# First full AdaLN block in raw Bass: chunked multi-head retention, group norm, gating, and int8-style FFN across five hand-synchronised engines

A Trainium2 kernel in raw Bass, reviewed for correctness before it was run.

## The reference

~~~python
import numpy as np
import jax
import jax.numpy as jnp
def _softmax(x, axis=-1):
    return jax.nn.softmax(x, axis=axis)
def _gelu(x):
    return jax.nn.gelu(x, approximate=True)
def _silu(x):
    return jax.nn.silu(x)
def _sigmoid(x):
    return jax.nn.sigmoid(x)
def _layernorm(x, axis=-1, eps=1e-05):
    m = jnp.mean(x, axis=axis, keepdims=True)
    v = jnp.var(x, axis=axis, keepdims=True)
    return (x - m) / jnp.sqrt(v + eps)
def _scatter_add(tgt, idx, src, axis=0):
    return tgt.at[idx].add(src)
def _segment_sum(src, seg, n):
    return jax.ops.segment_sum(src, seg, n)
kernel_name = 'mk_adaln_d1_jaxref_r8_967b26'
def setup_inputs(seed: int=0):
    np.random.seed(seed)
    _w = jnp.asarray
    def _L0_attn_setup():
        import jax, jax.numpy as jnp
        import numpy as np
        B, T, C = (2, 256, 128)
        NHEADS = 16
        HEAD_DIM = C // NHEADS
        THETA = 10000.0
        SCALE_BASE = 512.0
        GN_EPS = 1e-05
        def _rotate_half(x):
            x1 = x[..., 0::2]
            x2 = x[..., 1::2]
            return jnp.stack([-x2, x1], axis=-1).reshape(x.shape)
        def _rope_xpos(q, k, T):
            d = q.shape[-1]
            half = jnp.arange(0, d, 2, dtype=jnp.float32)
            inv_freq = 1.0 / THETA ** (half / d)
            t = jnp.arange(T, dtype=jnp.float32)
            freqs = t[:, None] * inv_freq[None, :]
            freqs = jnp.repeat(freqs, 2, axis=-1)
            scale_vec = (half + 0.4 * d) / (1.4 * d)
            power = (t - T // 2) / SCALE_BASE
            scale = scale_vec[None, :] ** power[:, None]
            scale = jnp.repeat(scale, 2, axis=-1)
            cos, sin = (jnp.cos(freqs), jnp.sin(freqs))
            q = q * (cos * scale) + _rotate_half(q) * (sin * scale)
            k = k * (cos / scale) + _rotate_half(k) * (sin / scale)
            return (q, k)
        def _decay_mask(T):
            gamma = 1.0 - 2.0 ** (-5.0 - jnp.arange(NHEADS, dtype=jnp.float32))
            idx = jnp.arange(T)
            diff = idx[:, None] - idx[None, :]
            causal = diff >= 0
            expn = jnp.where(causal, diff, 0).astype(jnp.float32)
            return jnp.where(causal[None], gamma[:, None, None] ** expn[None], 0.0)
        key = jax.random.key(seed)
        ks = jax.random.split(key, 4)
        s = 0.02
        return {'x': jax.random.normal(ks[0], (B, T, C), jnp.float32), 'w_qkv': jax.random.normal(ks[1], (3 * C, C), jnp.float32) * s, 'w_gated': jax.random.normal(ks[2], (C, C), jnp.float32) * s, 'w_proj': jax.random.normal(ks[3], (C, C), jnp.float32) * s, 'gn_weight': jnp.ones((C,), jnp.float32), 'gn_bias': jnp.zeros((C,), jnp.float32)}
    _L0_attn_in = _L0_attn_setup()
    def _L0_ffn_setup():
        import jax, jax.numpy as jnp
        import numpy as np
        B, S, IN, OUT = (4, 1024, 128, 128)
        EPS = 1e-06
        def _xla_quantized_matmul(x2d, weight_q, weight_scale):
            amax = jnp.max(jnp.abs(x2d), axis=-1, keepdims=True)
            x_scale = jnp.maximum(amax, EPS) / 127.0
            x_q = jnp.clip(jnp.round(x2d / x_scale), -128, 127).astype(jnp.int8)
            acc = jax.lax.dot_general(x_q, weight_q, (((1,), (1,)), ((), ())), preferred_element_type=jnp.int32)
            return acc.astype(jnp.float32) * x_scale * weight_scale[None, :]
        key = jax.random.key(seed)
        k1, k2, k3, k4 = jax.random.split(key, 4)
        x = jax.random.normal(k1, (B, S, IN), dtype=jnp.float32)
        weight_q = jax.random.randint(k2, (OUT, IN), -128, 128, dtype=jnp.int32).astype(jnp.int8)
        weight_scale = jax.random.uniform(k3, (OUT,), dtype=jnp.float32, minval=0.001, maxval=0.01)
        bias = jax.random.normal(k4, (OUT,), dtype=jnp.float32) * 0.01
        return {'x': x, 'weight_q': weight_q, 'weight_scale': weight_scale, 'bias': bias}
    _L0_ffn_in = _L0_ffn_setup()
    _L0_c = _w((lambda *s: np.random.randn(*s).astype(np.float32) * 0.05)(1, 128))
    _L0_wmod = _w((lambda *s: np.random.randn(*s).astype(np.float32) * 0.05)(128, 6 * 128) * 128 ** (-0.5))
    _d = {'L0_attn_x': _L0_attn_in['x'], 'L0_attn_w_qkv': _L0_attn_in['w_qkv'], 'L0_attn_w_gated': _L0_attn_in['w_gated'], 'L0_attn_w_proj': _L0_attn_in['w_proj'], 'L0_attn_gn_weight': _L0_attn_in['gn_weight'], 'L0_attn_gn_bias': _L0_attn_in['gn_bias'], 'L0_ffn_weight_q': _L0_ffn_in['weight_q'], 'L0_ffn_weight_scale': _L0_ffn_in['weight_scale'], 'L0_ffn_bias': _L0_ffn_in['bias'], 'L0_c': _L0_c, 'L0_wmod': _L0_wmod}
    _x0 = _d['L0_attn_x']
    _d['L0_attn_x'] = jax.random.normal(jax.random.fold_in(jax.random.key(seed), 1), (1, 2048, 128), dtype=_x0.dtype)
    del _x0
    return _d
def reference(L0_attn_x, L0_attn_w_qkv, L0_attn_w_gated, L0_attn_w_proj, L0_attn_gn_weight, L0_attn_gn_bias, L0_ffn_weight_q, L0_ffn_weight_scale, L0_ffn_bias, L0_c, L0_wmod):
    def _L0_attn_ref(x, w_qkv, w_gated, w_proj, gn_weight, gn_bias):
        import jax, jax.numpy as jnp
        import numpy as np
        B, T, C = (2, 256, 128)
        NHEADS = 16
        HEAD_DIM = C // NHEADS
        THETA = 10000.0
        SCALE_BASE = 512.0
        GN_EPS = 1e-05
        def _rotate_half(x):
            x1 = x[..., 0::2]
            x2 = x[..., 1::2]
            return jnp.stack([-x2, x1], axis=-1).reshape(x.shape)
        def _rope_xpos(q, k, T):
            d = q.shape[-1]
            half = jnp.arange(0, d, 2, dtype=jnp.float32)
            inv_freq = 1.0 / THETA ** (half / d)
            t = jnp.arange(T, dtype=jnp.float32)
            freqs = t[:, None] * inv_freq[None, :]
            freqs = jnp.repeat(freqs, 2, axis=-1)
            scale_vec = (half + 0.4 * d) / (1.4 * d)
            power = (t - T // 2) / SCALE_BASE
            scale = scale_vec[None, :] ** power[:, None]
            scale = jnp.repeat(scale, 2, axis=-1)
            cos, sin = (jnp.cos(freqs), jnp.sin(freqs))
            q = q * (cos * scale) + _rotate_half(q) * (sin * scale)
            k = k * (cos / scale) + _rotate_half(k) * (sin / scale)
            return (q, k)
        def _decay_mask(T):
            gamma = 1.0 - 2.0 ** (-5.0 - jnp.arange(NHEADS, dtype=jnp.float32))
            idx = jnp.arange(T)
            diff = idx[:, None] - idx[None, :]
            causal = diff >= 0
            expn = jnp.where(causal, diff, 0).astype(jnp.float32)
            return jnp.where(causal[None], gamma[:, None, None] ** expn[None], 0.0)
        Bx, Tx, Cx = x.shape
        qkv = x @ w_qkv.T
        q, k, v = jnp.split(qkv, 3, axis=-1)
        def to_heads(u):
            return u.reshape(Bx, Tx, NHEADS, HEAD_DIM).transpose(0, 2, 1, 3)
        q, k, v = (to_heads(q), to_heads(k), to_heads(v))
        q, k = _rope_xpos(q, k, Tx)
        mask = _decay_mask(Tx)
        scores = jnp.einsum('bhtd,bhsd->bhts', q, k) * HEAD_DIM ** (-0.5)
        scores = scores * mask[None]
        y = jnp.einsum('bhts,bhsd->bhtd', scores, v)
        y = y.transpose(0, 2, 1, 3).reshape(Bx, Tx, Cx)
        yt = y.transpose(0, 2, 1).reshape(Bx, NHEADS, HEAD_DIM, Tx)
        mean = yt.mean(axis=(2, 3), keepdims=True)
        var = yt.var(axis=(2, 3), keepdims=True)
        yn = (yt - mean) / jnp.sqrt(var + GN_EPS)
        yn = yn.reshape(Bx, Cx, Tx)
        yn = yn * gn_weight[None, :, None] + gn_bias[None, :, None]
        yn = yn.transpose(0, 2, 1)
        out = jax.nn.silu(x @ w_gated.T) * yn
        return out @ w_proj.T
    def _L0_ffn_ref(x, weight_q, weight_scale, bias):
        import jax, jax.numpy as jnp
        import numpy as np
        B, S, IN, OUT = (4, 1024, 128, 128)
        EPS = 1e-06
        def _xla_quantized_matmul(x2d, weight_q, weight_scale):
            amax = jnp.max(jnp.abs(x2d), axis=-1, keepdims=True)
            x_scale = jnp.maximum(amax, EPS) / 127.0
            x_q = jnp.clip(jnp.round(x2d / x_scale), -128, 127).astype(jnp.int8)
            acc = jax.lax.dot_general(x_q, weight_q, (((1,), (1,)), ((), ())), preferred_element_type=jnp.int32)
            return acc.astype(jnp.float32) * x_scale * weight_scale[None, :]
        orig_shape = x.shape
        x2d = x.reshape(-1, orig_shape[-1])
        out = _xla_quantized_matmul(x2d, weight_q, weight_scale)
        out = out.reshape(*orig_shape[:-1], out.shape[-1])
        out = out + bias
        return out
    x = L0_attn_x
    mod = (_silu(L0_c) @ L0_wmod).reshape(L0_c.shape[0], 6, 1, -1)
    sa, ca, ga, sb, cb, gb = (mod[:, 0], mod[:, 1], mod[:, 2], mod[:, 3], mod[:, 4], mod[:, 5])
    ga = (2 * (ga >= 0) - 1) * jnp.maximum(jnp.abs(ga), 0.25)
    gb = (2 * (gb >= 0) - 1) * jnp.maximum(jnp.abs(gb), 0.25)
    h = _layernorm(x, axis=-1) * (1 + ca) + sa
    x = x + ga * _L0_attn_ref(h, L0_attn_w_qkv, L0_attn_w_gated, L0_attn_w_proj, L0_attn_gn_weight, L0_attn_gn_bias)
    h = _layernorm(x, axis=-1) * (1 + cb) + sb
    x = x + gb * _L0_ffn_ref(h, L0_ffn_weight_q, L0_ffn_weight_scale, L0_ffn_bias)
    return x
_drawn_inputs = setup_inputs
def setup_inputs(seed=0):
    import zlib
    import numpy as np
    out = dict(_drawn_inputs(seed))
    spreads = {'L0_attn_gn_weight': (1.0, 0.6), 'L0_attn_gn_bias': (0.0, 0.8)}
    factors = {'L0_attn_w_qkv': 6.682,
     'L0_attn_w_gated': 6.633,
     'L0_attn_w_proj': 6.669,
     'L0_ffn_bias': 38.667}
    for name, (base, spread) in spreads.items():
        noise = np.random.default_rng([zlib.crc32(name.encode()), seed]).standard_normal(out[name].shape)
        drawn = base * np.exp(spread * noise) if base else spread * noise
        out[name] = jnp.asarray(drawn.astype(out[name].dtype))
    for name, factor in factors.items():
        out[name] = (out[name] * factor).astype(out[name].dtype)
    return out
~~~

## The kernel

A first version; none has passed the check yet.

The kernel computes the whole block for 2048 tokens in four groups of 512. Retention is split into 32-token chunks: masked scores within a chunk, plus a decayed state carried between chunks by one VectorE scan per group. Heads and chunks are packed into shared matmuls through block-diagonal buffers (`QG`, `KX`, `VX`, `VB`). The FFN rounds activations with a magic constant and multiplies them by the gated weights split into three bf16 parts, and explicit semaphores let the five engines overlap.

~~~python
from contextlib import ExitStack
import numpy as np
import concourse.bass as bass
from concourse import mybir
F32 = mybir.dt.float32
BF16 = mybir.dt.bfloat16
I32 = mybir.dt.int32
ALU = mybir.AluOpType
ACT = mybir.ActivationFunctionType
AX = mybir.AxisListType
P = 128
T = 2048
C = 128
H, D = 16, 8
L = 32
NJ = P // L
NG = H // NJ
TILES = T // P
GT = 4
GROUPS = TILES // GT
GW = GT * P
NC = GW // L
SLOTS = NC + 1
LN_EPS = 1e-5
Q_EPS = 1e-6
Q_MAX = 127.0
ROUND = 12582912.0
WIDTHS = dict(ident=P, ropec=TILES * 2 * D, ropes=TILES * 2 * D, mask=P, qdec=L, vdec=H, jmask=NJ, kmask=L,
              decay=SLOTS, heads=P)
AT, _n = {}, 0
for _k, _w in WIDTHS.items():
    AT[_k] = (_n, _n + _w)
    _n += _w
CONSTS = _n
def constants():
    gamma = 1.0 - 2.0 ** (-5.0 - np.arange(H))
    half = np.arange(0, D, 2, dtype=np.float32)
    inv_freq = (np.float32(1.0) / np.float32(10000.0) ** (half / np.float32(D))).astype(np.float32)
    t = np.arange(T, dtype=np.float32)
    angle = (t[:, None] * inv_freq[None, :]).astype(np.float32).astype(np.float64)
    scale = ((half + 0.4 * D) / (1.4 * D))[None, :].astype(np.float64) ** ((t - T // 2) / 512.0)[:, None]
    cos, sin = np.cos(angle), np.sin(angle)
    def table(first, second):
        return np.concatenate([first, second], axis=1)
    ropec = np.stack([table(cos * scale, cos * scale), table(cos / scale, cos / scale)], axis=1)
    ropes = np.stack([table(-sin * scale, sin * scale), table(-sin / scale, sin / scale)], axis=1)
    by_tile = lambda a: a.reshape(TILES, P, 2 * D).transpose(1, 0, 2).reshape(P, TILES * 2 * D)
    p = np.arange(P)
    pos = np.arange(L)
    head_of = p // D
    j, s = p // L, p % L
    head = NJ * np.arange(NG)[None, :] + j[:, None]
    mask = (pos[None, None, :] >= s[:, None, None]) * gamma[head][:, :, None] ** (-float(L)) * D ** -0.5
    c = {
        "ident": np.eye(P),
        "ropec": by_tile(ropec),
        "ropes": by_tile(ropes),
        "mask": mask.reshape(P, P),
        "qdec": gamma[head_of][:, None] ** pos[None, :],
        "vdec": gamma[None, :] ** (L - p % L)[:, None],
        "jmask": (head_of % NJ)[:, None] == np.arange(NJ)[None, :],
        "kmask": ((head_of % NJ)[:, None] == (pos // D)[None, :]) * D ** -0.5,
        "decay": np.where(np.arange(SLOTS)[None, :] == 0, 0.0, gamma[head_of][:, None] ** float(L)),
        "heads": (head_of[:, None] == head_of[None, :]) / float(D),
    }
    return np.concatenate([np.asarray(c[k], np.float32) for k in WIDTHS], axis=1)
def build(nc, x, wqkv, wgate, wproj, gnw, gnb, wq8, wscale, fbias, cvec, wmod, consts, out):
    with ExitStack() as ctx:
        def sb(name, shape, dt=F32):
            return ctx.enter_context(nc.sbuf_tensor(name, shape, dt))
        def sem(name):
            return ctx.enter_context(nc.semaphore(name))
        X = sb("X", [P, TILES, C])
        K = sb("K", [P, CONSTS])
        Wqkv = sb("Wqkv", [C, 3 * C])
        Wg = sb("Wg", [C, C])
        Wp = sb("Wp", [C, C])
        Wmod = sb("Wmod", [C, 6 * C])
        Gn = sb("Gn", [C, 2])
        Cc = sb("Cc", [C, 1])
        W8 = sb("W8", [C, C], I32)
        Frow = sb("Frow", [P, 2, C])
        const = {k: K[:, a:b] for k, (a, b) in AT.items()}
        ones = sb("ones", [P, P])
        expo = sb("expo", [P, GT])
        silu_c = sb("silu_c", [C, 1])
        silu_b = sb("silu_b", [C, P])
        mcol = sb("mcol", [C, 2])
        mrow = sb("mrow", [P, 4, C])
        gate_abs = sb("gate_abs", [P, 2, C])
        gate_sgn = sb("gate_sgn", [P, 2, C])
        gate_big = sb("gate_big", [P, 2, C])
        gate = sb("gate", [P, 2, C])
        cb1 = sb("cb1", [P, C])
        WpG = sb("WpG", [C, C])
        gscale = sb("gscale", [P, C])
        gbias = sb("gbias", [P, C])
        wf0 = sb("wf0", [C, C])
        wf = sb("wf", [C, C])
        wf1 = sb("wf1", [C, C])
        wf2 = sb("wf2", [C, C])
        wpart = sb("wpart", [C, 3, C], BF16)
        st1 = sb("st1", [P, TILES, 6])
        mv1 = sb("mv1", [P, TILES, 2])
        ve1 = sb("ve1", [P, TILES])
        rs1 = sb("rs1", [P, TILES])
        XN = sb("XN", [P, 2, GT, C])
        HT = sb("HT", [C, 2, GW])
        SG = sb("SG", [C, T])
        T1 = sb("T1", [P, 2, 2 * C])
        T2 = sb("T2", [P, 2, 2 * C])
        QK = sb("QK", [P, 2, GT, 2 * C])
        VD = sb("VD", [P, 2, GT, C])
        QT = sb("QT", [C, 2, GW])
        QG = sb("QG", [C, 2, NG, GW])
        KX = sb("KX", [C, 2, NC, NJ, L])
        VX = sb("VX", [P, 2, NC, NG, L])
        VB = sb("VB", [P, 2, GT, NJ, C])
        AM = sb("AM", [P, 3, GW])
        KV = sb("KV", [C, 2, L, SLOTS])
        SC = sb("SC", [C, 2, L, SLOTS])
        DEC = sb("DEC", [C, L, SLOTS])
        Y = sb("Y", [C, T])
        gst = sb("gst", [C, GROUPS, 6])
        gmv = sb("gmv", [C, 2])
        ge2 = sb("ge2", [C, 2])
        ghead = sb("ghead", [C, 2])
        gsq = sb("gsq", [C, 1])
        gve = sb("gve", [C, 1])
        grs = sb("grs", [C, 1])
        gA = sb("gA", [C, 1])
        gmA = sb("gmA", [C, 1])
        gB = sb("gB", [C, 1])
        TY = sb("TY", [C, 2, GW])
        OT = sb("OT", [C, 2, GW])
        X2 = sb("X2", [P, 2, GT, C])
        XB = sb("XB", [P, 2, GT, C])
        st2 = sb("st2", [P, TILES, 6])
        mv2 = sb("mv2", [P, TILES, 2])
        ve2 = sb("ve2", [P, TILES])
        rs2 = sb("rs2", [P, TILES])
        Z = sb("Z", [P, 2, GT, C])
        ZC = sb("ZC", [P, 2, GT, C])
        H2 = sb("H2", [P, 2, GT, C])
        am = sb("am", [P, TILES])
        xs = sb("xs", [P, TILES])
        rx = sb("rx", [P, TILES])
        U = sb("U", [P, 2, GT, C])
        rbias = sb("rbias", [P, 2])
        XQ = sb("XQ", [C, 2, GW], BF16)
        OUT = sb("OUT", [P, 2, GT, C])
        pT = [ctx.enter_context(nc.psum_tensor(f"pT{i}", [P, GW], F32)) for i in range(2)]
        pQ = [ctx.enter_context(nc.psum_tensor(f"pQ{i}", [P, GW], F32)) for i in range(2)]
        pA = [ctx.enter_context(nc.psum_tensor(f"pA{i}", [P, GW], F32)) for i in range(2)]
        pY = ctx.enter_context(nc.psum_tensor("pY", [P, GW], F32))
        pS = ctx.enter_context(nc.psum_tensor("pS", [P, GW], F32))
        pF = [pQ[0], pQ[1]]
        pP = [pA[0], pA[1]]
        x_loaded = [sem(f"x_loaded{g}") for g in range(GROUPS)]
        consts_loaded = sem("consts_loaded")
        mod_loaded = sem("mod_loaded")
        weights_loaded = sem("weights_loaded")
        out_weights_loaded = sem("out_weights_loaded")
        dve_set = sem("dve_set")
        qg_zeroed, vb_zeroed, vx_zeroed = sem("qg_zeroed"), sem("vb_zeroed"), sem("vx_zeroed")
        silu_ready, silu_rows = sem("silu_ready"), sem("silu_rows")
        mod_psum, mcol_ready, mrow_ready = sem("mod_psum"), sem("mcol_ready"), sem("mrow_ready")
        mod_step = sem("mod_step")
        gates_ready = sem("gates_ready")
        ln1_stats, ln1_mv, ln1_ve, ln1_rstd = sem("ln1_stats"), sem("ln1_mv"), sem("ln1_ve"), sem("ln1_rstd")
        xn_ready, ht_psum, ht_ready = sem("xn_ready"), sem("ht_psum"), sem("ht_ready")
        qkv_psum, qkv_read = sem("qkv_psum"), sem("qkv_read")
        g_psum, g_ready = sem("g_psum"), sem("g_ready")
        rope_parts, qk_ready, vd_ready = sem("rope_parts"), sem("qk_ready"), sem("vd_ready")
        qt_psum, qt_ready, kt_psum, kx_ready = sem("qt_psum"), sem("qt_ready"), sem("kt_psum"), sem("kx_ready")
        qg_loaded = [sem("qg_loaded0"), sem("qg_loaded1")]
        vb_loaded = [sem("vb_loaded0"), sem("vb_loaded1")]
        vx_ready = sem("vx_ready")
        kv_psum, kv_ready, states_ready = sem("kv_psum"), sem("kv_ready"), sem("states_ready")
        a_psum, a_ready, y_partial = sem("a_psum"), sem("a_ready"), sem("y_partial")
        y_psum, y_ready, gn_stats = sem("y_psum"), sem("y_ready"), sem("gn_stats")
        gn_step, gn_psum, gn_ve, gn_rstd, gn_ready = (sem("gn_step"), sem("gn_psum"), sem("gn_ve"), sem("gn_rstd"),
                                                      sem("gn_ready"))
        ty_ready, ot_ready, proj_psum, x2_ready = sem("ty_ready"), sem("ot_ready"), sem("proj_psum"), sem("x2_ready")
        xb_ready = sem("xb_ready")
        ln2_stats, ln2_mv, ln2_ve, ln2_rstd = sem("ln2_stats"), sem("ln2_mv"), sem("ln2_ve"), sem("ln2_rstd")
        z_ready, zc_ready, h2_ready = sem("z_ready"), sem("zc_ready"), sem("h2_ready")
        amax_ready, xs_ready, rx_ready = sem("amax_ready"), sem("xs_ready"), sem("rx_ready")
        u_ready, u_psum, xq_ready = sem("u_ready"), sem("u_psum"), sem("xq_ready")
        ffn_psum, out_ready = sem("ffn_psum"), sem("out_ready")
        out_stored = [sem("out_stored0"), sem("out_stored1")]
        x_tiles = x.rearrange("(n p) c -> p n c", p=P)
        out_tiles = out.rearrange("(n p) c -> p n c", p=P)
        block = ctx.enter_context(nc.Block())
        @block.sync
        def _(sp):
            for g in range(GROUPS):
                sp.dma_start(X[:, GT * g:GT * g + GT, :], x_tiles[:, GT * g:GT * g + GT, :]).then_inc(x_loaded[g], 16)
                if g == 0:
                    sp.dma_start(Wqkv[:], wqkv).then_inc(weights_loaded, 16)
                    sp.dma_start(Wg[:], wgate).then_inc(weights_loaded, 16)
            sp.dma_start(Wp[:], wproj).then_inc(out_weights_loaded, 16)
            sp.dma_start(W8[:], wq8).then_inc(out_weights_loaded, 16)
            sp.dma_start(Gn[:, 0:1], gnw).then_inc(out_weights_loaded, 16)
            sp.dma_start(Gn[:, 1:2], gnb).then_inc(out_weights_loaded, 16)
            sp.dma_start(Frow[:, 0, :], wscale.partition_broadcast(P)).then_inc(out_weights_loaded, 16)
            sp.dma_start(Frow[:, 1, :], fbias.partition_broadcast(P)).then_inc(out_weights_loaded, 16)
            for g in range(GROUPS):
                b = g % 2
                sp.wait_ge(vb_zeroed, 1)
                sp.wait_ge(vd_ready, GT * (g + 1))
                if g >= 2:
                    sp.wait_ge(kv_psum, g - 1)
                for m in range(NJ):
                    rows = slice(L * m, L * m + L)
                    sp.dma_start(VB[rows, b, :, m, :], VD[rows, b, :, :]).then_inc(vb_loaded[b], 16)
                sp.wait_ge(qg_zeroed, 1)
                sp.wait_ge(qt_ready, g + 1)
                if g >= 2:
                    sp.wait_ge(y_psum, g - 1)
                for q in range(NG):
                    rows = slice(L * q, L * q + L)
                    sp.dma_start(QG[rows, b, q, :], QT[rows, b, :]).then_inc(qg_loaded[b], 16)
            for g in range(GROUPS):
                sp.wait_ge(out_ready, GT * (g + 1))
                sp.dma_start(out_tiles[:, GT * g:GT * g + GT, :], OUT[:, g % 2, :, :]).then_inc(out_stored[g % 2], 16)
            for b in range(2):
                sp.wait_ge(out_stored[b], 16 * (GROUPS // 2))
        @block.gpsimd
        def _(pool):
            pool.memset(ones[:], 1.0)
            pool.memset(expo[:], -0.5)
            pool.memset(rbias[:, 0:1], ROUND)
            pool.memset(rbias[:, 1:2], -ROUND)
            pool.memset(VB[:], 0.0).then_inc(vb_zeroed, 1)
            def reciprocal_root(mv, ve, rs, g, mv_ready, n, ve_ready, rs_ready, k):
                pool.wait_ge(mv_ready, n)
                t = slice(GT * g, GT * g + GT)
                pool.tensor_scalar(ve[:, t], mv[:, t, 1], LN_EPS, None, ALU.add).then_inc(ve_ready, 1)
                pool.wait_ge(ve_ready, k)
                pool.tensor_tensor(rs[:, t], ve[:, t], expo[:], ALU.pow).then_inc(rs_ready, 1)
            def add_rotations(g):
                for i in range(GT):
                    n = GT * g + i
                    pool.wait_ge(rope_parts, 2 * (n + 1))
                    if g >= 2:
                        pool.wait_ge(kv_psum, g - 1)
                    pool.tensor_tensor(QK[:, g % 2, i, :], T1[:, n % 2, :], T2[:, n % 2, :], ALU.add)\
                        .then_inc(qk_ready, 1)
            reciprocal_root(mv1, ve1, rs1, 0, ln1_mv, GT, ln1_ve, ln1_rstd, 1)
            pool.memset(QG[:], 0.0).then_inc(qg_zeroed, 1)
            pool.memset(VX[:], 0.0).then_inc(vx_zeroed, 1)
            for g in range(GROUPS):
                if g + 1 < GROUPS:
                    reciprocal_root(mv1, ve1, rs1, g + 1, ln1_mv, GT * (g + 2), ln1_ve, ln1_rstd, g + 2)
                add_rotations(g)
            pool.wait_ge(gn_ve, 1)
            pool.tensor_tensor(grs[:], gve[:], expo[:, 0:1], ALU.pow).then_inc(gn_rstd, 1)
            for g in range(GROUPS):
                b = g % 2
                pool.wait_ge(x2_ready, g + 1)
                if g >= 2:
                    pool.wait_ge(out_ready, GT * (g - 1))
                pool.tensor_tensor(XB[:, b], X2[:, b], gbias[:, None, :].to_broadcast([P, GT, C]), ALU.add)\
                    .then_inc(xb_ready, 1)
                reciprocal_root(mv2, ve2, rs2, g, ln2_mv, GT * (g + 1), ln2_ve, ln2_rstd, g + 1)
                pool.wait_ge(zc_ready, g + 1)
                if g >= 2:
                    pool.wait_ge(u_ready, GT * (g - 1))
                pool.tensor_tensor(H2[:, b], ZC[:, b], mrow[:, 1:2, :].to_broadcast([P, GT, C]), ALU.add)\
                    .then_inc(h2_ready, 1)
        @block.scalar
        def _(act):
            act.dma_start(Cc[:], cvec).then_inc(mod_loaded, 16)
            act.dma_start(Wmod[:], wmod).then_inc(mod_loaded, 16)
            act.dma_start(K[:], consts).then_inc(consts_loaded, 16)
            act.wait_ge(mod_loaded, 32)
            act.activation(silu_c[:], Cc[:], ACT.Silu).then_inc(silu_ready, 1)
            act.wait_ge(mod_psum, 1)
            act.copy(mrow[:], pS[:].rearrange("p (a c) -> p a c", a=4)).then_inc(mrow_ready, 1)
            def norm_in(g):
                b = g % 2
                act.wait_ge(mcol_ready, 2)
                act.wait_ge(ht_psum, g + 1)
                if g >= 2:
                    act.wait_ge(g_psum, g - 1)
                act.activation(HT[:, b, :], pT[0][:], ACT.Identity, bias=mcol[:, 0:1], scale=mcol[:, 1:2])\
                    .then_inc(ht_ready, 1)
            def gate_in(g):
                act.wait_ge(g_psum, g + 1)
                act.activation(SG[:, GW * g:GW * g + GW], pT[1][:], ACT.Silu).then_inc(g_ready, 1)
            def spread_k(g):
                act.wait_ge(consts_loaded, 16)
                act.wait_ge(kt_psum, g + 1)
                if g >= 2:
                    act.wait_ge(a_psum, GT * (g - 1))
                for j in range(NJ):
                    act.activation(KX[:, g % 2, :, j, :], pT[1][:].rearrange("p (n t) -> p n t", t=L), ACT.Copy,
                                   scale=const["jmask"][:, j:j + 1])\
                        .then_inc(kx_ready, 1)
            def spread_v(g):
                b = g % 2
                act.wait_ge(vx_zeroed, 1)
                act.wait_ge(vd_ready, GT * (g + 1))
                if g >= 2:
                    act.wait_ge(y_psum, g - 1)
                src = VD[:, b].rearrange("p i (q c) -> p i q c", q=NG)
                for m in range(NJ):
                    for j in range(NJ):
                        act.copy(VX[L * j:L * j + L, b, m::NJ, :, D * j:D * j + D],
                                 src[L * m:L * m + L, :, :, D * j:D * j + D]).then_inc(vx_ready, 1)
            norm_in(0)
            gate_in(0)
            for g in range(GROUPS):
                spread_k(g)
                if g + 1 < GROUPS:
                    norm_in(g + 1)
                spread_v(g)
                if g + 1 < GROUPS:
                    gate_in(g + 1)
                act.wait_ge(y_psum, g + 1)
                act.copy(Y[:, GW * g:GW * g + GW], pY[:]).then_inc(y_ready, 1)
            def normed_y(g):
                if g >= 2:
                    act.wait_ge(ot_ready, g - 1)
                act.activation(TY[:, g % 2, :], Y[:, GW * g:GW * g + GW], ACT.Identity, bias=gB[:], scale=gA[:])\
                    .then_inc(ty_ready, 1)
            act.wait_ge(gn_ready, 2)
            normed_y(0)
            for g in range(GROUPS):
                b = g % 2
                if g + 1 < GROUPS:
                    normed_y(g + 1)
                act.wait_ge(rx_ready, g + 1)
                act.wait_ge(h2_ready, g + 1)
                if g >= 2:
                    act.wait_ge(u_psum, g - 1)
                for i in range(GT):
                    n = GT * g + i
                    act.activation(U[:, b, i, :], H2[:, b, i, :], ACT.Identity, bias=rbias[:, 0:1],
                                   scale=rx[:, n:n + 1]).then_inc(u_ready, 1)
                act.wait_ge(u_psum, g + 1)
                if g >= 2:
                    act.wait_ge(ffn_psum, g - 1)
                act.activation(XQ[:, b, :], pT[b][:], ACT.Identity, bias=rbias[:, 1:2]).then_inc(xq_ready, 1)
        @block.vector
        def _(dve):
            def ln1(g):
                dve.wait_ge(x_loaded[g], 16)
                for i in range(GT):
                    n = GT * g + i
                    dve.bn_stats(st1[:, n, :], X[:, n, :]).then_inc(ln1_stats, 1)
                for i in range(GT):
                    n = GT * g + i
                    dve.wait_ge(ln1_stats, n + 1)
                    dve.bn_aggr(mv1[:, n, :], st1[:, n, :]).then_inc(ln1_mv, 1)
            def ln1_apply(g):
                dve.wait_ge(ln1_rstd, g + 1)
                if g >= 2:
                    dve.wait_ge(ht_psum, g - 1)
                for i in range(GT):
                    n = GT * g + i
                    dve.tensor_scalar(XN[:, g % 2, i, :], X[:, n, :], mv1[:, n, 0:1], rs1[:, n:n + 1],
                                      ALU.subtract, ALU.mult).then_inc(xn_ready, 1)
            ropec = const["ropec"].rearrange("p (n a d) -> p n a d", n=TILES, a=2)
            ropes = const["ropes"].rearrange("p (n a r i) -> p n a r i", n=TILES, a=2, r=2)
            def rope(g, i):
                b = g % 2
                dve.wait_ge(consts_loaded, 16)
                n = GT * g + i
                ps = pQ[n % 2]
                dve.wait_ge(qkv_psum, n + 1)
                if n >= 2:
                    dve.wait_ge(qk_ready, n - 1)
                dve.tensor_tensor(T1[:, n % 2, :].rearrange("p (a h d) -> p a h d", a=2, h=H),
                                  ps[:, 0:2 * C].rearrange("p (a h d) -> p a h d", a=2, h=H),
                                  ropec[:, n, :, None, :].to_broadcast([P, 2, H, D]), ALU.mult)\
                    .then_inc(rope_parts, 1)
                for a in range(2):
                    src = ps[:, C * a:C * a + C].rearrange("p (h r i) -> p h r i", h=H, r=2)
                    ins = dve.tensor_tensor(
                        T2[:, n % 2, C * a:C * a + C].rearrange("p (h r i) -> p h r i", h=H, r=2),
                        src[:, :, ::-1, :], ropes[:, n, a, None, :, :].to_broadcast([P, H, 2, D // 2]), ALU.mult)
                ins.then_inc(rope_parts, 1)
                if i == 0 and g >= 2:
                    dve.wait_ge(vb_loaded[b], 16 * NJ * (g // 2))
                    dve.wait_ge(vx_ready, NJ * NJ * (g - 1))
                dve.tensor_tensor(VD[:, b, i, :].rearrange("p (h d) -> p h d", h=H),
                                  ps[:, 2 * C:3 * C].rearrange("p (h d) -> p h d", h=H),
                                  const["vdec"][:, :, None].to_broadcast([P, H, D]), ALU.mult)\
                    .then_inc(vd_ready, 1)
            def decay_q(g):
                dve.wait_ge(qt_psum, g + 1)
                if g >= 2:
                    dve.wait_ge(qg_loaded[g % 2], 16 * NG * (g // 2))
                dve.tensor_tensor(QT[:, g % 2, :].rearrange("p (n t) -> p n t", t=L),
                                  pT[0][:].rearrange("p (n t) -> p n t", t=L),
                                  const["qdec"][:, None, :].to_broadcast([C, NC, L]), ALU.mult).then_inc(qt_ready, 1)
            def states(g):
                b = g % 2
                if g >= 2:
                    dve.wait_ge(y_psum, g - 1)
                if g == 0:
                    dve.memset(KV[:, 0, :, 0:1], 0.0).then_inc(kv_ready, 1)
                else:
                    dve.wait_ge(states_ready, g)
                    dve.tensor_copy(KV[:, b, :, 0], SC[:, 1 - b, :, NC]).then_inc(kv_ready, 1)
                dve.wait_ge(kv_psum, g + 1)
                dve.tensor_tensor(KV[:, b, :, 1:SLOTS].rearrange("p e n -> p n e"),
                                  pS[:].rearrange("p (n e) -> p n e", e=L),
                                  const["kmask"][:, None, :].to_broadcast([C, NC, L]), ALU.mult).then_inc(kv_ready, 1)
                dve.wait_ge(kv_ready, 2 * (g + 1))
                dve.tensor_tensor_scan(SC[:, b].rearrange("p e n -> p (e n)"), DEC[:].rearrange("p e n -> p (e n)"),
                                       KV[:, b].rearrange("p e n -> p (e n)"), 0.0, ALU.mult, ALU.add)\
                    .then_inc(states_ready, 1)
            def mask_scores(n):
                dve.wait_ge(a_psum, n + 1)
                if n >= 3:
                    dve.wait_ge(y_partial, n - 2)
                dve.tensor_tensor(AM[:, n % 3, :].rearrange("p (m t) -> p m t", m=NJ),
                                  pA[n % 2][:].rearrange("p (m t) -> p m t", m=NJ),
                                  const["mask"][:, None, :].to_broadcast([P, NJ, P]), ALU.mult).then_inc(a_ready, 1)
            ln1(0)
            dve.wait_ge(silu_ready, 1)
            dve.memset(silu_b[:], 1.0).then_inc(mod_step, 1)
            dve.wait_ge(mod_step, 1)
            dve.tensor_scalar(silu_b[:], silu_b[:], silu_c[:, 0:1], None, ALU.mult).then_inc(silu_rows, 1)
            dve.wait_ge(mod_psum, 1)
            dve.tensor_copy(mcol[:, 0:1], pA[0][:, 0:1]).then_inc(mcol_ready, 1)
            dve.tensor_scalar(mcol[:, 1:2], pA[0][:, 1:2], 1.0, None, ALU.add).then_inc(mcol_ready, 1)
            ln1_apply(0)
            dve.wait_ge(consts_loaded, 16)
            dve.tensor_copy(DEC[:], const["decay"][:, None, :].to_broadcast([C, L, SLOTS])).then_inc(mod_step, 1)
            ln1(1)
            for i in range(GT):
                rope(0, i)
            ln1_apply(1)
            decay_q(0)
            dve.wait_ge(mod_step, 2)
            for g in range(GROUPS):
                states(g)
                if g + 2 < GROUPS:
                    ln1(g + 2)
                for i in range(GT):
                    mask_scores(GT * g + i)
                    if g + 1 < GROUPS:
                        rope(g + 1, i)
                if g + 2 < GROUPS:
                    ln1_apply(g + 2)
                if g + 1 < GROUPS:
                    decay_q(g + 1)
                if g == 0:
                    dve.wait_ge(mrow_ready, 1)
                    gates = mrow[:, ::3, :]
                    dve.scalar_tensor_tensor(gate_abs[:], gates, -1.0, gates, ALU.mult, ALU.max).then_inc(mod_step, 1)
                    dve.tensor_scalar(gate_sgn[:], gates, 0.0, 2.0, ALU.is_ge, ALU.mult).then_inc(mod_step, 1)
                    dve.tensor_scalar(cb1[:], mrow[:, 2, :], 1.0, None, ALU.add).then_inc(mod_step, 1)
                    dve.wait_ge(mod_step, 5)
                    dve.tensor_scalar(gate_big[:], gate_abs[:], 0.25, None, ALU.max).then_inc(mod_step, 1)
                    dve.wait_ge(mod_step, 6)
                    dve.scalar_tensor_tensor(gate[:], gate_sgn[:], -1.0, gate_big[:], ALU.add, ALU.mult)\
                        .then_inc(mod_step, 1)
                    dve.wait_ge(out_weights_loaded, 16 * 6)
                    dve.tensor_copy(wf0[:], W8[:]).then_inc(mod_step, 1)
                    dve.wait_ge(mod_step, 8)
                    dve.tensor_tensor(WpG[:], Wp[:], gate[:, 0, :], ALU.mult).then_inc(gates_ready, 1)
                    dve.tensor_tensor(gbias[:], Frow[:, 1, :], gate[:, 1, :], ALU.mult).then_inc(gates_ready, 1)
                    dve.tensor_tensor(gscale[:], Frow[:, 0, :], gate[:, 1, :], ALU.mult).then_inc(mod_step, 1)
                    dve.wait_ge(mod_step, 9)
                    dve.tensor_tensor(wf[:], wf0[:], gscale[:], ALU.mult).then_inc(mod_step, 1)
                    dve.wait_ge(mod_step, 10)
                    dve.tensor_copy(wpart[:, 0, :], wf[:]).then_inc(mod_step, 1)
                    dve.wait_ge(mod_step, 11)
                    dve.tensor_tensor(wf1[:], wf[:], wpart[:, 0, :], ALU.subtract).then_inc(mod_step, 1)
                    dve.wait_ge(mod_step, 12)
                    dve.tensor_copy(wpart[:, 1, :], wf1[:]).then_inc(mod_step, 1)
                    dve.wait_ge(mod_step, 13)
                    dve.tensor_tensor(wf2[:], wf1[:], wpart[:, 1, :], ALU.subtract).then_inc(mod_step, 1)
                    dve.wait_ge(mod_step, 14)
                    dve.tensor_copy(wpart[:, 2, :], wf2[:]).then_inc(gates_ready, 1)
                if g >= 1:
                    dve.wait_ge(y_ready, g)
                    dve.bn_stats(gst[:, g - 1, :], Y[:, GW * (g - 1):GW * g]).then_inc(gn_stats, 1)
            dve.wait_ge(y_ready, GROUPS)
            dve.bn_stats(gst[:, GROUPS - 1, :], Y[:, T - GW:T]).then_inc(gn_stats, 1)
            dve.wait_ge(gn_stats, GROUPS)
            dve.bn_aggr(gmv[:], gst[:].rearrange("p g s -> p (g s)")).then_inc(gn_step, 1)
            dve.wait_ge(gn_step, 1)
            dve.tensor_copy(ge2[:, 0:1], gmv[:, 0:1])
            dve.scalar_tensor_tensor(ge2[:, 1:2], gmv[:, 0:1], gmv[:, 0:1], gmv[:, 1:2], ALU.mult, ALU.add)\
                .then_inc(gn_step, 1)
            dve.wait_ge(gn_psum, 1)
            dve.tensor_copy(ghead[:], pS[:, 0:2]).then_inc(gn_step, 1)
            dve.wait_ge(gn_step, 3)
            dve.tensor_tensor(gsq[:], ghead[:, 0:1], ghead[:, 0:1], ALU.mult).then_inc(gn_step, 1)
            dve.wait_ge(gn_step, 4)
            dve.scalar_tensor_tensor(gve[:], ghead[:, 1:2], LN_EPS, gsq[:], ALU.add, ALU.subtract).then_inc(gn_ve, 1)
            dve.wait_ge(gn_rstd, 1)
            dve.tensor_tensor(gA[:], Gn[:, 0:1], grs[:], ALU.mult).then_inc(gn_ready, 1)
            dve.wait_ge(gn_ready, 1)
            dve.tensor_tensor(gmA[:], ghead[:, 0:1], gA[:], ALU.mult).then_inc(gn_step, 1)
            dve.wait_ge(gn_step, 5)
            dve.tensor_tensor(gB[:], Gn[:, 1:2], gmA[:], ALU.subtract).then_inc(gn_ready, 1)
            def gated(g):
                dve.wait_ge(ty_ready, g + 1)
                if g >= 2:
                    dve.wait_ge(proj_psum, g - 1)
                dve.tensor_tensor(OT[:, g % 2, :], TY[:, g % 2, :], SG[:, GW * g:GW * g + GW], ALU.mult)\
                    .then_inc(ot_ready, 1)
            def ln2(g):
                b = g % 2
                dve.wait_ge(proj_psum, g + 1)
                if g >= 2:
                    dve.wait_ge(xb_ready, g - 1)
                    dve.wait_ge(z_ready, GT * (g - 1))
                dve.tensor_tensor(X2[:, b], X[:, GT * g:GT * g + GT, :], pP[b][:].rearrange("p (i c) -> p i c", i=GT),
                                  ALU.add).then_inc(x2_ready, 1)
                dve.wait_ge(x2_ready, g + 1)
                for i in range(GT):
                    dve.bn_stats(st2[:, GT * g + i, :], X2[:, b, i, :]).then_inc(ln2_stats, 1)
                for i in range(GT):
                    n = GT * g + i
                    dve.wait_ge(ln2_stats, n + 1)
                    dve.bn_aggr(mv2[:, n, :], st2[:, n, :]).then_inc(ln2_mv, 1)
            def modulate(g):
                b = g % 2
                dve.wait_ge(ln2_rstd, g + 1)
                if g >= 2:
                    dve.wait_ge(zc_ready, g - 1)
                for i in range(GT):
                    n = GT * g + i
                    dve.tensor_scalar(Z[:, b, i, :], X2[:, b, i, :], mv2[:, n, 0:1], rs2[:, n:n + 1],
                                      ALU.subtract, ALU.mult).then_inc(z_ready, 1)
                dve.wait_ge(z_ready, GT * (g + 1))
                if g >= 2:
                    dve.wait_ge(h2_ready, g - 1)
                dve.tensor_tensor(ZC[:, b], Z[:, b], cb1[:, None, :].to_broadcast([P, GT, C]), ALU.mult)\
                    .then_inc(zc_ready, 1)
            def scales(g):
                t = slice(GT * g, GT * g + GT)
                dve.wait_ge(h2_ready, g + 1)
                dve.tensor_reduce(am[:, t], H2[:, g % 2], AX.X, ALU.max, apply_absolute_value=True)\
                    .then_inc(amax_ready, 1)
                dve.wait_ge(amax_ready, g + 1)
                dve.tensor_scalar(xs[:, t], am[:, t], Q_EPS, 1.0 / Q_MAX, ALU.max, ALU.mult).then_inc(xs_ready, 1)
                dve.wait_ge(xs_ready, g + 1)
                dve.reciprocal(rx[:, t], xs[:, t]).then_inc(rx_ready, 1)
            def finish(g):
                b = g % 2
                dve.wait_ge(ffn_psum, g + 1)
                dve.wait_ge(xb_ready, g + 1)
                if g >= 2:
                    dve.wait_ge(out_stored[b], 16 * (g // 2))
                for i in range(GT):
                    n = GT * g + i
                    dve.scalar_tensor_tensor(OUT[:, b, i, :], pF[b][:, P * i:P * i + P], xs[:, n:n + 1], XB[:, b, i, :],
                                             ALU.mult, ALU.add).then_inc(out_ready, 1)
            gated(0)
            for g in range(GROUPS):
                ln2(g)
                if g + 1 < GROUPS:
                    gated(g + 1)
                modulate(g)
                if g >= 1:
                    finish(g - 1)
                scales(g)
            finish(GROUPS - 1)
        @block.tensor
        def _(pe):
            ident = const["ident"]
            pe.wait_ge(mod_loaded, 32)
            pe.wait_ge(silu_ready, 1)
            pe.matmul(pA[0][:, 0:1], Wmod[:, 0:C], silu_c[:], start=True, stop=True)
            pe.matmul(pA[0][:, 1:2], Wmod[:, C:2 * C], silu_c[:], start=True, stop=True)
            pe.wait_ge(silu_rows, 1)
            pe.matmul(pS[:], silu_b[:], Wmod[:, 2 * C:6 * C], start=True, stop=True).then_inc(mod_psum, 1)
            def transpose_x(g):
                b = g % 2
                pe.wait_ge(consts_loaded, 16)
                pe.wait_ge(xn_ready, GT * (g + 1))
                if g >= 1:
                    pe.wait_ge(qt_ready, g)
                for i in range(GT):
                    ins = pe.transpose(pT[0][:, P * i:P * i + P], XN[:, b, i, :], ident)
                ins.then_inc(ht_psum, 1)
            def project_qkv(g, i):
                n = GT * g + i
                pe.wait_ge(weights_loaded, 32)
                pe.wait_ge(ht_ready, g + 1)
                if n >= 2:
                    pe.wait_ge(vd_ready, n - 1)
                pe.matmul(pQ[n % 2][:, 0:3 * C], HT[:, g % 2, P * i:P * i + P], Wqkv[:], start=True, stop=True)\
                    .then_inc(qkv_psum, 1)
            def project_gate(g):
                if g >= 1:
                    pe.wait_ge(kx_ready, NJ * g)
                pe.matmul(pT[1][:], Wg[:], HT[:, g % 2, :], start=True, stop=True).then_inc(g_psum, 1)
            def transpose_qk(g):
                b = g % 2
                pe.wait_ge(ht_ready, g + 1)
                for i in range(GT):
                    pe.wait_ge(qk_ready, GT * g + i + 1)
                    ins = pe.transpose(pT[0][:, P * i:P * i + P], QK[:, b, i, 0:C], ident)
                ins.then_inc(qt_psum, 1)
                pe.wait_ge(g_ready, g + 1)
                for i in range(GT):
                    ins = pe.transpose(pT[1][:, P * i:P * i + P], QK[:, b, i, C:2 * C], ident)
                ins.then_inc(kt_psum, 1)
            def chunk_states(g):
                b = g % 2
                pe.wait_ge(vb_loaded[b], 16 * NJ * (g // 2 + 1))
                if g == 0:
                    pe.wait_ge(mrow_ready, 1)
                else:
                    pe.wait_ge(kv_ready, 2 * g)
                for i in range(GT):
                    for q in range(NG):
                        ch = slice(L * q, L * q + L)
                        ins = pe.matmul(pS[ch, P * i:P * i + P], QK[:, b, i, C + L * q:C + L * q + L],
                                        VB[:, b, i, :, ch], start=True, stop=True)
                ins.then_inc(kv_psum, 1)
            def scores(g, i):
                b, n = g % 2, GT * g + i
                if n >= 2:
                    pe.wait_ge(a_ready, n - 1)
                for m in range(NJ):
                    t = slice(P * i + L * m, P * i + L * m + L)
                    ins = pe.matmul(pA[n % 2][:, P * m:P * m + P], KX[:, b, NJ * i + m, :, :].rearrange("p j s -> p (j s)"), QG[:, b, :, t],
                                    start=True, stop=True)
                ins.then_inc(a_psum, 1)
            def times_v(g, i):
                b, n = g % 2, GT * g + i
                pe.wait_ge(a_ready, n + 1)
                for m in range(NJ):
                    k = NJ * i + m
                    for q in range(NG):
                        ins = pe.matmul(pY[L * q:L * q + L, L * k:L * k + L], VX[:, b, k, q, :],
                                        AM[:, n % 3, P * m + L * q:P * m + L * q + L],
                                        start=(k == 0), stop=False, skip_group_check=True)
                ins.then_inc(y_partial, 1)
            transpose_x(0)
            for i in range(GT):
                project_qkv(0, i)
            project_gate(0)
            for g in range(GROUPS):
                b = g % 2
                transpose_qk(g)
                if g + 1 < GROUPS:
                    transpose_x(g + 1)
                chunk_states(g)
                pe.wait_ge(qg_loaded[b], 16 * NG * (g // 2 + 1))
                pe.wait_ge(kx_ready, NJ * (g + 1))
                if g == 0:
                    pe.wait_ge(mcol_ready, 2)
                scores(g, 0)
                pe.wait_ge(vx_ready, NJ * NJ * (g + 1))
                if g >= 1:
                    pe.wait_ge(y_ready, g)
                for i in range(GT):
                    if i + 1 < GT:
                        scores(g, i + 1)
                    times_v(g, i)
                    if g + 1 < GROUPS:
                        project_qkv(g + 1, i)
                if g + 1 < GROUPS:
                    project_gate(g + 1)
                pe.wait_ge(states_ready, g + 1)
                for k in range(NC):
                    for q in range(NG):
                        ins = pe.matmul(pY[L * q:L * q + L, L * k:L * k + L], SC[:, b, :, k],
                                        QG[:, b, q, L * k:L * k + L], start=False, stop=True, skip_group_check=True)
                ins.then_inc(y_psum, 1)
            pe.wait_ge(gn_step, 2)
            pe.matmul(pS[:, 0:2], const["heads"], ge2[:], start=True, stop=True).then_inc(gn_psum, 1)
            def feed_forward(g):
                b = g % 2
                pe.wait_ge(xq_ready, g + 1)
                if g >= 2:
                    pe.wait_ge(out_ready, GT * (g - 1))
                for i in range(GT):
                    for w in range(3):
                        ins = pe.matmul(pF[b][:, P * i:P * i + P], XQ[:, b, P * i:P * i + P], wpart[:, w, :],
                                        start=(w == 0), stop=(w == 2))
                ins.then_inc(ffn_psum, 1)
            pe.wait_ge(gates_ready, 3)
            for g in range(GROUPS + 1):
                b = g % 2
                if g < GROUPS:
                    pe.wait_ge(ot_ready, g + 1)
                    if g >= 2:
                        pe.wait_ge(x2_ready, g - 1)
                    for i in range(GT):
                        ins = pe.matmul(pP[b][:, P * i:P * i + P], OT[:, b, P * i:P * i + P], WpG[:],
                                        start=True, stop=True)
                    ins.then_inc(proj_psum, 1)
                if g >= 1:
                    h = g - 1
                    pe.wait_ge(u_ready, GT * (h + 1))
                    if h >= 2:
                        pe.wait_ge(xq_ready, h - 1)
                    for i in range(GT):
                        ins = pe.transpose(pT[h % 2][:, P * i:P * i + P], U[:, h % 2, i, :], ident)
                    ins.then_inc(u_psum, 1)
                    feed_forward(h)
def kernel(**inputs):
    import concourse.bacc as bacc
    from concourse.bass_utils import run_bass_kernel_spmd as run
    a = {k: np.asarray(v) for k, v in inputs.items()}
    order = np.arange(C).reshape(H, D // 2, 2).transpose(0, 2, 1).reshape(C)
    rows = np.concatenate([order, C + order, 2 * C + np.arange(C)])
    arrays = {
        "x": a["L0_attn_x"].reshape(T, C),
        "wqkv": a["L0_attn_w_qkv"][rows].T,
        "wgate": a["L0_attn_w_gated"].T,
        "wproj": a["L0_attn_w_proj"].T,
        "gnw": a["L0_attn_gn_weight"].reshape(C, 1),
        "gnb": a["L0_attn_gn_bias"].reshape(C, 1),
        "wq8": a["L0_ffn_weight_q"].astype(np.int32).T,
        "wscale": a["L0_ffn_weight_scale"],
        "fbias": a["L0_ffn_bias"],
        "cvec": a["L0_c"].reshape(C, 1),
        "wmod": a["L0_wmod"],
        "consts": constants(),
    }
    arrays = {k: np.ascontiguousarray(v) for k, v in arrays.items()}
    nc = bacc.Bacc("TRN2", target_bir_lowering=False, num_devices=1)
    args = [nc.dram_tensor(k, v.shape, mybir.dt.from_np(v.dtype), kind="ExternalInput").ap() for k, v in arrays.items()]
    out = nc.dram_tensor("out", (T, C), F32, kind="ExternalOutput").ap()
    build(nc, *args, out)
    r = run(nc, [arrays], core_ids=[0])
    return r.results[0]["out"].reshape(1, T, C)
~~~

## The check

The check is the build for the chip, then a run in the instruction-level simulator with its race detector on. The run must end, and the outputs must be finite and agree with the reference within bounds. The ways it can end:

A. it passes
B. a data race: two accesses to the same memory (SBUF, PSUM or DRAM) that nothing orders, a PSUM bank conflict among them
C. a semaphore race: a wait that different increments can meet, or an increment or clear that is not ordered with a wait and can change what the wait sees
D. deadlock or hang: instructions wait on each other for ever, whether the build finds the cycle, the simulator stops, or the run times out
E. NaN or inf turns up in an output or on the way
F. wrong values: finite, but they differ from the reference by more than the check allows
G. a read of memory that was never written or still holds another tile's data, or an access out of bounds
H. the build refuses the kernel: no space, an operand or instruction that the hardware rules do not allow, or a check of the builder such as low-precision accumulation
I. the chip stops the program with an error

## The review, before the run

**PSUM.** Eight one-bank tensors fill all eight banks.
- `pT[0]`: `transpose_qk` waits `ht_ready, g + 1`, and `transpose_x(g+1)` waits `qt_ready` at g+1, so ACT and then DVE have read it.
- `pT[1]`: `project_gate(g)` waits `kx_ready, NJ * g`, and the K transposes wait `g_ready, g + 1`.
- `pQ`: `vd_ready, n - 1` follows rope's last read.
- `pA`: `a_ready, n - 1`; the modulation columns are covered by `mcol_ready, 2`.
- `pS`: `mrow_ready`, then `kv_ready, 2 * g`; the group-norm matmul follows `states_ready, 4`.
- `pY`: `y_ready, g` precedes the next group's first write.
- FFN reuse of `pT`, `pQ` and `pA` is held by `xq_ready`, `out_ready` and `x2_ready`.

No bank has two engines on it unordered.

**Accumulation in `pY`.** `start=(k == 0)` is issued once in each of the four quadrants. By the Trainium skill's PSUM page this clears the written-bits of the whole bank on that quadrant. Chunks k≥1 therefore overwrite, and the state product with `start=False` adds. All four quadrants are started before k=1.

**Reused SBUF buffers.**
- `VD`: `rope(g,0)` waits `vb_loaded[b]` at 64 and `vx_ready` at 16(g-1), covering the DMA and ACT readers.
- `VB` waits `kv_psum, g - 1`; `QG` and `VX` wait `y_psum, g - 1`; `KX` waits `a_psum, GT * (g - 1)`.
- `QK` waits `kv_psum`; `AM` has three slots and waits `y_partial, n - 2`; `SC` waits `y_psum, g - 1`.
- The tail buffers `TY`, `OT`, `X2`, `XB`, `ZC`, `H2`, `U`, `XQ` and `OUT` each wait on their reader from two groups earlier.

**DMA counts.** Four DMAs share `vb_loaded[b]`, and the waits are full totals of 64 and 128. Group 2 cannot issue until `kv_psum` shows that PE passed the first wait. `qg_loaded` is gated the same way by `y_psum`. `out_weights_loaded` waits for 96 from six DMAs.

**Same-engine dependencies.** `mod_step` runs 1 to 14 and every dependent step waits on it. `gn_step` reaches 5. `kv_ready, 2 * (g + 1)` precedes the scan. `expo` has no semaphore of its own, but Pool waits on a later Pool instruction (`ve_ready`) before reading it. `rbias` reaches ACT through `h2_ready`.

**Deadlock.** DVE issues `ln1(g+2)` before `rope(g+1)`, so Pool's `reciprocal_root` ahead of `add_rotations(g+1)` is always satisfied. ACT's `norm_in(g+1)` needs `transpose_x(g+1)`, which PE issues before it needs `vx_ready`. In the tail, PE runs `proj(g)` before the FFN of g-1, matching DVE's `ln2`, `gated`, `modulate`, `finish`, `scales`. No cycle found.

**Layout and arithmetic.** The decay is γ^t · γ^(L-s) · γ^(-L) = γ^(t-s) within a chunk. Between chunks it is γ^t times the scanned state, with `decay` zero at slot 0 to restart each row. The largest γ^(-32) is about 2.8. The even/odd row permutation matches the reversed half in `ropes`, and q and k share it. `mrow[:, ::3, :]` picks ga and gb. `U` lands near 1.5·2^23, where spacing is 1, so it rounds to nearest even; integers up to 127 are exact in bf16.

**Uninitialised reads.** `VB`, `QG` and `VX` are zeroed before their blocks are filled. `KV` slot 0 is set by memset or copy. All of `KX` is written each group.

**Space.** SBUF comes to about 199,600 bytes per partition, under the roughly 208 KiB the skill's SBUF page calls usable. About 78 semaphores are used.

**Least trusted place.** Operand forms the builder must accept: the reversed slice `src[:, :, ::-1, :]`, the 3-D moving operands `QG[:, b, :, t]` and `VB[:, b, i, :, ch]`, and 32-row outputs starting at partition 96. Outside the memsets, no operand has more than three free dimensions. The skill's TensorE page allows output starts of 0/32/64/96. ACT's quadrant-shifting copies into `VX` start on multiples of 32. A second, smaller doubt is a quantisation step flipping because of `rx` instead of division; each flip moves an output by under 0.01 and should be rare.

Chances: A 0.64, B 0.09, C 0.02, D 0.04, E 0.03, F 0.07, G 0.02, H 0.08, I 0.01.
Forecast: A.

## The result

The version passed the check.

## Why

No earlier try or run with a part left out is shown, so the account rests on reading the code. The pass confirms the whole and does not prove each link.

**`pY` accumulation.** `start=(k == 0)` fires once in each 32-partition quadrant. That clears the bank's written-bits there, so chunks 1 to 15 overwrite the old group and the state product with `start=False` adds. Had every chunk used `start=True`, each would have cleared its neighbours' bits. The state product would then have overwritten the in-chunk part of chunks 0 to 14. `pe.wait_ge(y_ready, g)` keeps the next group out until ACT has copied the bank.

**Shared DMA semaphores.** Each of `vb_loaded[b]` and `qg_loaded[b]` takes four DMAs per use, 64 counts, and is waited on only at 64 and 128.
- Both have two waiters, PE and DVE. PE's first wait is settled by `sp.wait_ge(kv_psum, g - 1)` and `sp.wait_ge(y_psum, g - 1)`.
- DVE's waits at group 2 come before the writes that raise `vd_ready` to 12 and `qt_ready` to 3, and SP needs those before it reissues.
- A wait for less than 64 could pass while one of the four blocks was still missing.

**State path.** `kv_ready` rises by two per group, so `pe.wait_ge(kv_ready, 2 * g)` means that DVE has finished reading `pS` for group g-1. Taken alone, a wait for 2g-1 would be met by the slot-0 write, with `pS` still to be read; here PE has also passed `states_ready` at g by then, and that scan follows the read. The scan waits `2 * (g + 1)`. `decay` is zero at slot 0, so each of the 32 rows restarts from its own carried value rather than from the end of the row before.

**Rotating buffers.** `AM` has three slots, and `y_partial, n - 2` says that tile n-3 was consumed. `pA` has two slots, and `a_ready, n - 1` says that tile n-2 was masked. `QK` waits `kv_psum`, whose matmul is the last PE reader of the K half. Taken alone, `kt_psum` would not cover that read; here `rope_parts` covers it as well, because DVE issues `rope(g, i)` after `states(g - 1)` has waited for `kv_psum` at g.

**Operations with no increment of their own.** The first half of `T2`, `ge2[:, 0:1]`, and the `expo` and `rbias` memsets are covered by an increment on a later instruction of the same engine. The race detector accepted this.

**Build order.** In trips 0 and 1 DVE issues `ln1(g + 2)` before `rope(g + 1, i)`, which meets Pool's `reciprocal_root` ahead of `add_rotations`. PE issues `transpose_x(g + 1)` before it needs `vx_ready`, which meets ACT's `norm_in(g + 1)` ahead of `spread_v(g)`. Moving `ln1(g + 2)` below the rope loop would hang from the second tile pair on. Pool would wait for `ln1_mv` before adding rotations, and DVE's rope would wait on `qk_ready`.

**Numbers.** The decay splits as γ^t · γ^(L-s) · γ^(-L), with a largest factor of about 2.8. Quantised integers are exact in bf16, and the weight is carried in three bf16 parts.

**Space.** The tensors sum to about 199,600 bytes per partition against about 213,000 usable.

The evidence does not settle how near the outputs came to the bounds, whether any rounding step flipped, or which other waits are redundant.

## On a chip

The Trainium skill's page "ScalarE: Activation LUTs" says that table results are not fp32-exact, and the code thresholds on one: `ALU.is_ge` takes the sign of a gate built from `Silu`, and the 0.25 floor turns a sign change into a jump of 0.5. By estimate the gates spread about 0.001 and the smallest of 256 sits near 6e-6, far above fp32 rounding, but the chip's `Silu` error is not shown. The unsignalled operations covered by a later increment, and the speed, are also not run on a chip.

## The review in hindsight

The forecast was right. What decided it was checking most reuse waits as a count against the buffer's last reader, then tracing the issue order of DVE, Pool, ACT and PE across a group boundary for a cycle. The `pY` paragraph also settled the one accumulation pattern that looks wrong at first sight.

There is one omission and one real gap. For `vb_loaded[b]`, and in the same way for `qg_loaded[b]`, the review named only PE's wait: "Group 2 cannot issue until `kv_psum` shows that PE passed the first wait". DVE waits on the same semaphores in `rope` and `decay_q`. Those waits also come before the next round, by `vd_ready` and `qt_ready`, which the review did not cite there.

In the numerics, "`mrow[:, ::3, :]` picks ga and gb" checked the indices but not the sign threshold that follows. That threshold is the largest jump in the kernel, bigger than the quantisation flip that was worked out.

The operand forms named as least trusted were accepted by the build.

## What to carry to other kernels

When several DMAs share a semaphore, wait only on full totals and list every engine that waits on it. Show that the next round cannot start before all the counted DMAs have landed, or, for each one, before its wait has passed. Where several accumulation groups are open at once in one PSUM bank and quadrant, set the start flag only on the first matmul issued there, and check that the groups use disjoint columns, so that each later product overwrites or adds as meant. In hand-synchronised loops, check the issue order of every engine across a trip boundary as well as the counts.
